# A change to a kernel

A Trainium2 kernel in Tile. Each change is traced through the code before it is run; then its result is given, and at the end why.

## The reference

~~~python
import numpy as np
import jax
import jax.numpy as jnp
def _softmax(x, axis=-1):
    return jax.nn.softmax(x, axis=axis)
def _gelu(x):
    return jax.nn.gelu(x, approximate=True)
def _silu(x):
    return jax.nn.silu(x)
def _sigmoid(x):
    return jax.nn.sigmoid(x)
def _layernorm(x, axis=-1, eps=1e-05):
    m = jnp.mean(x, axis=axis, keepdims=True)
    v = jnp.var(x, axis=axis, keepdims=True)
    return (x - m) / jnp.sqrt(v + eps)
def _scatter_add(tgt, idx, src, axis=0):
    return tgt.at[idx].add(src)
def _segment_sum(src, seg, n):
    return jax.ops.segment_sum(src, seg, n)
kernel_name = 'mk_gnn_preln_d2_gnn_r8_844b83'
def setup_inputs(seed: int=0):
    np.random.seed(seed)
    _w = jnp.asarray
    def _rec_inputs():
        import jax
        import jax.numpy as jnp
        _gk = jax.random.key(seed)
        x = -0.0002117 + 1 * jax.random.normal(jax.random.fold_in(_gk, 1), (6250, 512), jnp.float32)
        src = jax.random.randint(jax.random.fold_in(_gk, 2), (100000,), 0, 6250, jnp.int32)
        dst = jnp.minimum((6250 * jax.random.uniform(jax.random.fold_in(_gk, 3), (100000,)) ** 2.0).astype(jnp.int32), 49999)
        _o = jnp.argsort(dst, stable=True)
        src = src[_o]
        dst = dst[_o]
        edge_attr_8 = jax.random.uniform(jax.random.fold_in(_gk, 13), (100000, 8), jnp.float32, 0.0, 1)
        return (x, src, dst, edge_attr_8)
    x, src, dst, edge_attr_8 = _rec_inputs()
    def _L0_gnn_setup():
        import jax, jax.numpy as jnp
        import numpy as np
        N = 6250
        E = 100000
        IN_DIM = 512
        OUT_DIM = 64
        NUM_HEADS = 8
        NEG_SLOPE = 0.2
        key = jax.random.key(seed)
        ks = jax.random.split(key, 8)
        feat = jax.random.normal(ks[0], (N, IN_DIM), dtype=jnp.float32)
        dist = jax.random.uniform(ks[1], (E, NUM_HEADS), dtype=jnp.float32)
        src = jax.random.randint(ks[2], (E,), 0, N, dtype=jnp.int32)
        dst = jax.random.randint(ks[3], (E,), 0, N, dtype=jnp.int32)
        W = jax.random.normal(ks[4], (NUM_HEADS * OUT_DIM, IN_DIM), dtype=jnp.float32) / np.sqrt(IN_DIM)
        b = jax.random.normal(ks[5], (NUM_HEADS * OUT_DIM,), dtype=jnp.float32) * 0.01
        w_att_src = jax.random.normal(ks[6], (NUM_HEADS, OUT_DIM), dtype=jnp.float32)
        w_att_dst = jax.random.normal(ks[7], (NUM_HEADS, OUT_DIM), dtype=jnp.float32)
        return {'feat': feat, 'dist': dist, 'src': src, 'dst': dst, 'W': W, 'b': b, 'w_att_src': w_att_src, 'w_att_dst': w_att_dst}
    _L0_gnn_all = _L0_gnn_setup()
    _L0_gnn_in = {k: v for k, v in _L0_gnn_all.items() if k in ('W', 'b', 'w_att_src', 'w_att_dst')}
    del _L0_gnn_all
    def _L1_gnn_setup():
        import jax, jax.numpy as jnp
        import numpy as np
        N_NODES = 1250
        N_EDGES = 20000
        IN_DIM = 512
        OUT_DIM = 512
        LN_EPS = 1e-05
        key = jax.random.key(seed)
        k_x, k_src, k_ws, k_wn = jax.random.split(key, 4)
        x = jax.random.normal(k_x, (N_NODES, IN_DIM), dtype=jnp.float32)
        edge_src = jax.random.randint(k_src, (N_EDGES,), 0, N_NODES, dtype=jnp.int32)
        edge_dst = jnp.repeat(jnp.arange(N_NODES, dtype=jnp.int32), N_EDGES // N_NODES)
        deg = jnp.full((N_NODES,), float(N_EDGES // N_NODES), dtype=jnp.float32)
        scale = 1.0 / np.sqrt(IN_DIM)
        W_self = jax.random.normal(k_ws, (OUT_DIM, IN_DIM), dtype=jnp.float32) * scale
        W_neigh = jax.random.normal(k_wn, (OUT_DIM, IN_DIM), dtype=jnp.float32) * scale
        bias = jnp.zeros((OUT_DIM,), dtype=jnp.float32)
        gamma = jnp.ones((OUT_DIM,), dtype=jnp.float32)
        beta = jnp.zeros((OUT_DIM,), dtype=jnp.float32)
        return {'x': x, 'edge_src': edge_src, 'edge_dst': edge_dst, 'deg': deg, 'W_self': W_self, 'W_neigh': W_neigh, 'bias': bias, 'gamma': gamma, 'beta': beta}
    _L1_gnn_all = _L1_gnn_setup()
    _L1_gnn_in = {k: v for k, v in _L1_gnn_all.items() if k in ('W_self', 'W_neigh', 'bias', 'gamma', 'beta')}
    del _L1_gnn_all
    return {'x': x, 'src': src, 'dst': dst, 'edge_attr_8': edge_attr_8, 'L0_gnn_W': _L0_gnn_in['W'], 'L0_gnn_b': _L0_gnn_in['b'], 'L0_gnn_w_att_src': _L0_gnn_in['w_att_src'], 'L0_gnn_w_att_dst': _L0_gnn_in['w_att_dst'], 'L1_gnn_W_self': _L1_gnn_in['W_self'], 'L1_gnn_W_neigh': _L1_gnn_in['W_neigh'], 'L1_gnn_bias': _L1_gnn_in['bias'], 'L1_gnn_gamma': _L1_gnn_in['gamma'], 'L1_gnn_beta': _L1_gnn_in['beta']}
def reference(x, src, dst, edge_attr_8, L0_gnn_W, L0_gnn_b, L0_gnn_w_att_src, L0_gnn_w_att_dst, L1_gnn_W_self, L1_gnn_W_neigh, L1_gnn_bias, L1_gnn_gamma, L1_gnn_beta):
    import jax
    import jax.numpy as jnp
    def _L0_gnn_ref(feat, dist, src, dst, W, b, w_att_src, w_att_dst):
        import jax, jax.numpy as jnp
        import numpy as np
        N = 6250
        E = 100000
        IN_DIM = 512
        OUT_DIM = 64
        NUM_HEADS = 8
        NEG_SLOPE = 0.2
        h = jax.nn.leaky_relu(feat @ W.T + b, negative_slope=NEG_SLOPE)
        h = h.reshape(N, NUM_HEADS, OUT_DIM)
        e_src = jnp.sum(h * w_att_src, axis=-1)
        e_dst = jnp.sum(h * w_att_dst, axis=-1)
        e = jax.nn.leaky_relu(e_src[src] + e_dst[dst], negative_slope=NEG_SLOPE)
        m = jax.ops.segment_max(e, dst, num_segments=N)
        ex = jnp.exp(e - m[dst])
        s = jax.ops.segment_sum(ex, dst, num_segments=N)
        a = ex / s[dst] * dist
        msg = h[src] * a[:, :, None]
        out = jax.ops.segment_sum(msg, dst, num_segments=N)
        return out.reshape(N, NUM_HEADS * OUT_DIM)
    def _L1_gnn_ref(x, edge_src, edge_dst, deg, W_self, W_neigh, bias, gamma, beta):
        import jax, jax.numpy as jnp
        import numpy as np
        N_NODES = 1250
        N_EDGES = 20000
        IN_DIM = 512
        OUT_DIM = 512
        LN_EPS = 1e-05
        n = x.shape[0]
        h_self = jnp.einsum('nd,od->no', x, W_self)
        neigh_sum = jax.ops.segment_sum(x[edge_src], edge_dst, num_segments=n)
        neigh_mean = neigh_sum / jnp.maximum(deg, 1.0)[:, None]
        h_neigh = jnp.einsum('nd,od->no', neigh_mean, W_neigh)
        h = h_self + h_neigh + bias
        mu = jnp.mean(h, axis=-1, keepdims=True)
        var = jnp.mean(jnp.square(h - mu), axis=-1, keepdims=True)
        h = (h - mu) * jax.lax.rsqrt(var + LN_EPS)
        return h * gamma + beta
    deg = jnp.maximum(jax.ops.segment_sum(jnp.ones(dst.shape, jnp.float32), dst, num_segments=6250), 1.0)
    h = jnp.maximum(_layernorm(x, axis=-1), 0.0)
    x = x + _L0_gnn_ref(h, edge_attr_8, src, dst, L0_gnn_W, L0_gnn_b, L0_gnn_w_att_src, L0_gnn_w_att_dst)
    h = jnp.maximum(_layernorm(x, axis=-1), 0.0)
    x = x + _L1_gnn_ref(h, src, dst, deg, L1_gnn_W_self, L1_gnn_W_neigh, L1_gnn_bias, L1_gnn_gamma, L1_gnn_beta)
    return x
_drawn_inputs = setup_inputs
def setup_inputs(seed=0):
    import zlib
    import numpy as np
    out = dict(_drawn_inputs(seed))
    spreads = {'L1_gnn_bias': (0.0, 0.1), 'L1_gnn_gamma': (1.0, 0.2), 'L1_gnn_beta': (0.0, 0.1)}
    factors = {'L0_gnn_b': 8.0}
    for name, (base, spread) in spreads.items():
        noise = np.random.default_rng([zlib.crc32(name.encode()), seed]).standard_normal(out[name].shape)
        drawn = base * np.exp(spread * noise) if base else spread * noise
        out[name] = jnp.asarray(drawn.astype(out[name].dtype))
    for name, factor in factors.items():
        out[name] = (out[name] * factor).astype(out[name].dtype)
    return out
~~~

## The kernel

This version passes the check below. Parts that the changes do not touch are left out, as marked.

~~~python
from contextlib import ExitStack
import concourse.bass as bass
import concourse.tile as tile
from concourse import mybir
from concourse.bass import ds
from concourse._compat import with_exitstack
FT = mybir.dt.float32
FR = mybir.dt.float32r
I32 = mybir.dt.int32
AF = mybir.ActivationFunctionType
OP = mybir.AluOpType
AX = mybir.AxisListType
N, D, E, H = 6250, 512, 100000, 8
# ... lines 14 to 16 left out
NQ = 4
NL = 196
ES = NL * 128
T = 3
NW = 66
M = 64
LA = 2
NB = 4
KR = 9
# ... lines 26 to 33 left out
AW = 521
GRP = (4, 2, 1, 1)
CH = 10
# ... lines 37 to 39 left out
def gnn_kernel(ctx, tc, x, srcp, dstp, attrp, wt0, b0, wsrc, wdst, wts, wtn, bias1, gamma1, beta1, out):
    nc = tc.nc
    V, A, G, S, P = nc.vector, nc.scalar, nc.gpsimd, nc.sync, nc.tensor
# ... lines 43 to 51 left out
    h1_d = dram("h1_d", [NP, D])
# ... lines 53 to 55 left out
    def bank(tag, bufs=1):
        if tag == "m":
            m_[0] ^= 1
            tag, bufs = ("b", "f")[m_[0]], 1
        return ps.tile([128, 512], FT, name="ps_" + tag, tag=tag, bufs=bufs)
# ... lines 61 to 133 left out
    def load_weight(tmp, w, name, eng=A):
        raw = tmp.tile([128, 4, D], FT, name=name + "_raw", bufs=1)
# ... lines 136 to 138 left out
    def split_weight(keep, raw, name, engs=(V, V, V, V)):
        hi = keep.tile([128, 4, D], FR, name=name + "_whi")
        lo = keep.tile([128, 4, D], FR, name=name + "_wlo")
        for k in range(4):
            A.activation(hi[:, k], raw[:, k], AF.Copy)
            engs[k].tensor_tensor(out=lo[:, k], in0=raw[:, k], in1=hi[:, k].bitcast(FT), op=OP.subtract)
        return hi, lo
    def rstd_of(pool, var, width, name, dest=None, n=None):
        n = n or width
        v, y, t_ = (pool.tile([128, width], FT, name=name + "_" + c)[:, 0:n] for c in "vyt")
        V.scalar_tensor_tensor(v, var, 1.0, epsc.to_broadcast([128, n]), op0=OP.mult, op1=OP.add)
        yield
        yield from root_of(v, y, t_, dest)
        return y if dest is None else dest
    def root_of(v, y, t_, dest=None):
        A.activation(y, v, AF.Ln)
        A.activation(y, y, AF.Exp, scale=-0.5)
# ... lines 156 to 160 left out
        V.scalar_tensor_tensor(y if dest is None else dest, t_, 1.5, y, op0=OP.add, op1=OP.mult)
# ... lines 162 to 165 left out
    rpos = con.tile([128, KR], FT, name="rpos")
# ... lines 167 to 174 left out
    dpool = pro.enter_context(tc.tile_pool(name="dpool", bufs=2))
    tmp = pro.enter_context(tc.tile_pool(name="tmp", bufs=1))
# ... lines 177 to 181 left out
    def load_x(g):
        n, t0 = sizes[g], first[g]
        xg[g] = dpool.tile([128, 5, D], FT, name="xg", bufs=4)
# ... lines 185 to 194 left out
    ip = pro.enter_context(tc.tile_pool(name="ip", bufs=1))
    bqi = ip.tile([128, 3], I32, name="bqi")
    S.dma_start(bqi, bass.AP(tensor=dstp.tensor, offset=dstp.offset + 1 + E // 4, ap=[[0, 128], [E // 4, 3]]),
                allow_slow_non_contiguous=True)
# ... lines 199 to 210 left out
    def i_convert():
        A.activation(dnf, dn, AF.Copy)
        yield
        A.activation(dpf, dp, AF.Copy)
# ... lines 215 to 230 left out
    def i_starts():
        yield
        yield
        p = bank("s")
        P.matmul(p[:, 0:4], ones, cnt, start=True, stop=True)
# ... lines 236 to 252 left out
    def attr_load(c):
        nt = min(CH * T, NL - c * CH * T)
        AN[c] = attrs[0:NQ * CH * T]
        for q in range(NQ):
            S.dma_start(attrs[q * nt:(q + 1) * nt, :],
                        attrp[ds(sreg[q] + c * CH * T * 128, nt * 128), :].rearrange("(t e) h -> t (e h)", e=128))
# ... lines 259 to 264 left out
    def i_float():
        for a_, b_ in ((dnnf, dnn), (snf, sn), (dppf, dpp)):
            for q in range(0, NQ, 2):
                A.activation(a_[:, q:q + 2], b_[:, q:q + 2], AF.Copy)
                yield
    dstt = ip.tile([128, NQ, NL], FT, name="dstt")
    def i_turn(srcs, dest, f):
        p = bank("z")
        pv = p[:, 0:392].rearrange("p (q t) -> p q t", q=4)
        for q in range(NQ):
            P.transpose(pv[:, q], srcs[:, q, f], ident[0:98, 0:98])
        A.activation(dest[:, :, f * 98:f * 98 + 98], pv, AF.Copy)
        yield
    def i_pen():
# ... lines 279 to 284 left out
        for q in range(NQ):
            for f in range(2):
                S.dma_start(pen_d[q * H:q * H + H, f * ES // 2:(f + 1) * ES // 2].rearrange("h (p e) -> p h e", e=128),
                            pen[:, q, None, f].to_broadcast([98, H, 128]))
# ... lines 289 to 295 left out
    def i_base():
        V.tensor_copy(dfr, dstt[0:1, :, 0:NL:T])
        V.tensor_scalar(bmx, bhi[0:1, :], -float(M), 0.0, op0=OP.add, op1=OP.max)
        V.tensor_tensor(out=br, in0=dfr, in1=bmx.unsqueeze(2).to_broadcast([1, NQ, NW]), op=OP.min)
# ... lines 300 to 307 left out
    def i_spread():
        for row, dest in ((br, bbs), (dfr, dfb)):
            p = bank("z")
            pv = p[:, 0:NQ * NW]
            P.matmul(pv, ones[0:1, :], row.rearrange("p q w -> p (q w)"), start=True, stop=True)
            yield
            V.tensor_copy(dest.rearrange("p q w -> p (q w)"), pv)
            yield
    def i_rel():
        w = NW - 1
        for q in range(NQ):
            p_, q2 = divmod(q, 2)
            G.tensor_tensor(out=dsr[:, 0:w, p_, :, q2], in0=dstt[:, q, 0:w * T].rearrange("p (w j) -> p w j", j=T),
                            in1=bbs[:, q, 0:w].unsqueeze(2).to_broadcast([128, w, T]), op=OP.subtract)
            G.tensor_tensor(out=dsr[:, w, p_, 0:1, q2], in0=dstt[:, q, w * T:w * T + 1], in1=bbs[:, q, w:w + 1],
                            op=OP.subtract)
            yield
    def i_shift():
        for q in range(NQ):
            p_, q2 = divmod(q, 2)
            r = slice(64 * q2, 64 * q2 + 64)
            V.tensor_tensor(out=shp[r, p_, 1:NW], in0=bbs[r, q, 1:NW], in1=bbs[r, q, 0:NW - 1], op=OP.subtract)
        yield
        rf = ip.tile([128, KR - 1], FT, name="rf")
        rm = ip.tile([128, KR - 1], FT, name="rm")
        V.memset(rpos, 0.0)
        rp = rpos[:, 1:KR]
        for q in range(NQ):
            V.tensor_tensor(out=rf, in0=dfb[:, q, 1:KR], in1=bbs[:, q, 0:KR - 1], op=OP.subtract)
# ... lines 337 to 342 left out
    R = 64
    sl = {}
    def i_slot1():
        G.iota(sl_at, pattern=[[SB, 10], [1, SA_]], base=S0, channel_multiplier=0, allow_small_or_imprecise_dtypes=True)
        G.iota(spare, pattern=[[0, 16], [1, 8]], base=SPARE, channel_multiplier=0, allow_small_or_imprecise_dtypes=True)
# ... lines 348 to 382 left out
    def i_slot2():
        p = bank("s")
        P.transpose(p[0:R, 0:R], sl["key"].to_broadcast([R, R]), ident[0:R, 0:R])
# ... lines 386 to 392 left out
        p2 = bank("z")
        P.matmul(p2[0:R, 0:2], pm, sl["rk"], start=True, stop=True)
# ... lines 395 to 402 left out
    def i_slot3():
        p = bank("s")
        P.transpose(p[0:R, 0:R], sl["u"].to_broadcast([R, R]), ident[0:R, 0:R])
# ... lines 406 to 414 left out
        oh = ip.tile([R, 128], FT, name="oh_s")
        V.tensor_scalar(oh, iota[0:R, 0:128], tcol, None, op0=OP.is_equal)
        r50 = ip.tile([R, 2], FT, name="r50")
        V.scalar_tensor_tensor(oh2, oh, 1.0, spare[0:R], op0=OP.mult, op1=OP.mult, accum_out=r50[:, 1:2])
# ... lines 419 to 421 left out
        p2 = bank("z")
        P.matmul(p2[0:1, 0:128], r50[:, 0:1], oh, start=True, stop=True)
# ... lines 424 to 428 left out
    def i_flag():
        f = ip.tile([1, 8], FT, name="fl")
        n = NW - 1 - KR
# ... lines 432 to 437 left out
        V.tensor_tensor(out=wn, in0=wn, in1=b1.unsqueeze(2).to_broadcast([1, NQ, NW]), op=OP.min)
# ... lines 439 to 456 left out
        e1 = dstt[0:1, :, KR * T + LA:(NW - 1) * T:T]
        V.tensor_tensor(out=wn[:, :, 0:n], in0=e1, in1=b1.unsqueeze(2).to_broadcast([1, NQ, n]), op=OP.is_le)
        V.tensor_tensor(out=br[:, :, 0:n], in0=e1, in1=dfr[:, :, KR:NW - 1], op=OP.is_equal)
# ... lines 460 to 480 left out
    def stats(t):
# ... lines 482 to 486 left out
        if by_act(t):
            junk = dpool.tile([128, D], FT, name="junk_a", bufs=1)
            A.activation(junk, xg[g][:, i], AF.Copy, scale=-1.0 / D, accum_out=av[:, i, 0:1])
            A.activation(junk, xg[g][:, i], AF.Square, bias=av[:, i, 0:1], accum_out=av[:, i, 1:2])
# ... lines 491 to 496 left out
    def scales(g):
# ... lines 498 to 500 left out
        parts = [(mv[:, 0:sp], slice(0, sp), 1.0, -1.0)] + ([(av[:, sp:n], slice(sp, n), 1.0 / D, 1.0)] if sp < n else [])
        for m, c, f, _ in parts:
            V.scalar_tensor_tensor(v[:, c], m[:, :, 1], f, epsc.to_broadcast([128, m.shape[1]]), op0=OP.mult, op1=OP.add)
# ... lines 504 to 509 left out
    def product(pt, hi, lo, whi_, wlo_, last, stop=False):
        for k in range(4):
            for a_, w_ in ((hi, whi_), (hi, wlo_), (lo, whi_)):
                P.matmul(pt, a_[:, k], w_[:, k], start=not last[0], stop=stop and k == 3 and w_ is whi_ and a_ is lo)
                last[0] = True
    def norm(t):
        g, i = where[t]
        st["hn", t] = hn = dpool.tile([128, D], FT, name="hn")
        A.activation(hn, xg[g][:, i], AF.Identity, scale=rsg[g][:, i:i + 1], bias=nbg[g][:, i:i + 1])
    def turn(t):
        hn = st.pop(("hn", t))
        pt = bank("tb"[t % 2])
        for k in range(4):
            P.transpose(pt[:, k * 128:k * 128 + 128], hn[:, k * 128:k * 128 + 128], ident)
        hi = dpool.tile([128, 4, 128], FR, name="hi", bufs=4)
        A.activation(hi.rearrange("p k n -> p (k n)"), pt, AF.Relu)
        lo = dpool.tile([128, 4, 128], FR, name="lo", bufs=4)
# ... lines 527 to 529 left out
    def multiply(t):
# ... lines 531 to 534 left out
        P.matmul(pm, ones_r, brow0, start=False, stop=True)
        st["pm", t] = pm
    def mult(t):
        pm = st.pop(("pm", t))
        raw = dpool.tile([128, D], FT, name="raw")
        A.activation(raw, pm, AF.Copy)
        hr = dpool.tile([128, RW + H], FT, name="hr", bufs=5)
        V.scalar_tensor_tensor(hr[:, 0:D], pm, 0.2, raw, op0=OP.mult, op1=OP.max)
        pr = dpool.tile([128, 2, D], FT, name="pr", bufs=3)
        if t < NT - 2:
            G.tensor_tensor(out=pr, in0=hr[:, None, 0:D].to_broadcast([128, 2, D]), in1=watt, op=OP.mult)
            st["pr", t] = (pr, hr)
            return
        for a, (dest, c) in enumerate(((h0_d, slice(0, RW)), (ed_d, slice(RW, RW + H)))):
# ... lines 549 to 620 left out
    cb = bank("c")
# ... lines 622 to 624 left out
    kp = ctx.enter_context(tc.tile_pool(name="kp", bufs=1))
    keep = kp.tile([128, LATES + 1, D], FT, name="keep")
    lay0 = ExitStack()
    gp = lay0.enter_context(tc.tile_pool(name="gp", bufs=1))
    penb = [gp.tile([NQ * H, T * 128 + 1], FT, name=f"penb{i}") for i in range(4)]
    gbuf = gp.tile([128, NB, NQ, T, RW], FT, name="gbuf")
    lp = lay0.enter_context(tc.tile_pool(name="lp", bufs=2))
    GT, ES_, OHs, OHTs, PEN, AT, ZP, E_, PB, ET, MF, MR, NX, EX, AA, WS, WC, CS, FP, FD, RS, F9, SA, AP_ = ({} for _ in range(24))
    breg = {}
    def njof(k):
        return T if k < NW - 1 else 1
    def base(k, q):
        k -= k % GRP[q]
        if (k, q) not in breg:
            breg[k, q] = S.value_load(btab[0:1, q, k:k + 1], min_val=0, max_val=N - M)
        return breg[k, q]
    def gather(k):
        GT[k] = g_ = gbuf[:, k % NB]
        tiles = [(q, j) for q, j in TILES if j < njof(k)]
        if k >= NW - 3:
            tiles.sort(key=lambda t: t[1])
        for q, j in tiles:
            c = k * T + j
            G.indirect_dma_start(out=g_[:, q, j, :], out_offset=None, in_=h0_d,
                                 in_offset=bass.IndirectOffsetOnAxis(ap=idx[:, q, c:c + 1], axis=0))
    def attr_turn(k, h):
        c, kk = divmod(k, CH)
        if kk == CH - 3 + h // 4 and (k < 0 or (c + 1) * CH < NW):
            c += 1
            nt = min(CH * T, NL - c * CH * T)
            if h == 0:
# ... lines 656 to 662 stand in the diff
                AN.pop(c)
    def attr_copy(k, h):
        if h in AP_:
            pv = AP_.pop(h)
            A.activation(AT[k // CH + 1][:, h:h + 4, 0:pv.shape[2]], pv, AF.Copy)
    def ed_tile(k, p):
        return edb[k // GRP[1] % 3 if p == 0 else 3 + k % 3]
    def load_edges(k):
        n = njof(k) * 128
        for p in (1, 0):
            if p == 0 and k % GRP[1]:
                continue
            eb = ed_tile(k, p)
            for q2 in range(2):
                S.dma_start(eb[64 * q2:64 * q2 + 64, (2 * p + q2) * H:(2 * p + q2 + 1) * H], ed_d[ds(base(k, 2 * p + q2), M), :])
        PEN[k] = pn = penb[k % 4]
        S.dma_start(pn[:, 0:n + 1], pen_d[:, k * T * 128:k * T * 128 + n + 1])
    def onehot(k, bufs=5):
        nj = njof(k)
        OHs[k] = oh = lp.tile([128, 2, T, 2, M], FT, name="oh", bufs=bufs)
        if nj == T:
            V.tensor_tensor(out=oh.rearrange("p a j b n -> p (a j b) n"),
                            in0=c_iota[:, None, :].to_broadcast([128, 4 * T, M]),
                            in1=dsr[:, k].rearrange("p a j b -> p (a j b)").unsqueeze(2).to_broadcast([128, 4 * T, M]),
                            op=OP.is_equal)
        else:
            for p in range(2):
                V.tensor_tensor(out=oh[:, p, 0], in0=c_iota[:, None, :].to_broadcast([128, 2, M]),
                                in1=dsr[:, k, p, 0, :].unsqueeze(2).to_broadcast([128, 2, M]), op=OP.is_equal)
    def carry_sel(k, dt=FT):
        CS[k] = cs = lp.tile([128, 2, 128], dt, name="cs")
        V.tensor_tensor(out=cs, in0=c_kj[:, None, :].to_broadcast([128, 2, 128]),
                        in1=shp[:, :, k:k + 1].to_broadcast([128, 2, 128]), op=OP.is_equal)
    def front_turn(k, p):
        if p == 0:
            OHTs[k] = lp.tile([128, 2, T * 128], FT, name="oht")
        FP[k, p] = pt = bank("t")
        for j in range(njof(k)):
            P.transpose(pt[:, j * 128:j * 128 + 128], OHs[k][:, p, j].rearrange("e b n -> e (b n)"), ident)
    def front_copy(k, p):
        n = njof(k) * 128
        A.activation(OHTs[k][:, p, 0:n], FP.pop((k, p))[:, 0:n], AF.Copy)
    def front_dst(k):
        n = njof(k) * 128
        oht = OHTs.pop(k)
        ZP[k] = z = bank("z")
        for p in range(2):
            P.matmul(z[0:NQ * H, 0:n], ed_tile(k, p), oht[:, p, 0:n], start=(p == 0), stop=False, skip_group_check=True)
    def parts(k, i):
        return range(0, min(LA, njof(k))) if i == 0 else range(LA, njof(k))
    def soft_src(k, i):
        for j in parts(k, i):
            P.matmul(ZP[k][0:NQ * H, j * 128:j * 128 + 128], ES_[k, i][:, j - i * LA], ident, start=False, stop=True,
                     skip_group_check=True)
        ES_.pop((k, i), None)
    def soft_pick(k, i):
        js = parts(k, i)
        if js:
            ES_[k, i] = es = lp.tile([128, (LA, T - LA)[i], NQ * H], FT, name=f"es{i}")
            A.activation(es[:, 0:len(js)].rearrange("p j (q h) -> p j q h", q=NQ),
                         GT[k][:, :, js[0]:js[-1] + 1, D:RW].rearrange("p q j h -> p j q h"), AF.Copy)
    def soft_copy(k):
        n = njof(k) * 128
        E_[k] = e = lp.tile([NQ * H, T * 128], FT, name="e")
        A.activation(e[:, 0:n], ZP[k][0:NQ * H, 0:n], AF.Copy)
    def max_before(k):
        n = njof(k) * 128
# ... lines 730 to 732 left out
    def max_ahead(k):
        n = min(LA, njof(k)) * 128
        NX[k] = nx = lp.tile([NQ * H, LA * 128], FT, name="nx", bufs=1)
        V.tensor_tensor_scan(nx[:, n - 1::-1], PEN[k][:, n:0:-1], ZP[k][0:NQ * H, n - 1::-1], ms[0:NQ * H], op0=OP.add,
                             op1=OP.max)
    def max_all(k):
        n = njof(k) * 128
        MR[k] = mr = lp.tile([NQ * H, T * 128], FT, name="mr")
        V.tensor_tensor_scan(mr[:, n - 1::-1], PEN.pop(k)[:, n:0:-1], MF[k][:, n - 1::-1],
                             NX.pop(k + 1)[:, 0:1] if k + 1 < NW else ms[0:NQ * H], op0=OP.add, op1=OP.max)
        MF.pop(k - 1, None)
        MR.pop(k - 2, None)
    def soft_turn(k, i):
        if i == 0:
            PB[k] = bank("b")
        pb = PB[k][:, 0:2 * T * NQ * H].rearrange("p (i j c) -> p i j c", i=2, j=T)
        src = (E_, MR)[i][k]
        for j in range(njof(k)):
            P.transpose(pb[:, i, j], src[:, j * 128:j * 128 + 128], ident[0:NQ * H, 0:NQ * H])
    def soft_back(k):
        ET[k] = t_ = lp.tile([128, 2, T * NQ * H], FT, name="et")
        w = njof(k) * NQ * H
        A.activation(t_[:, :, 0:w], PB[k][:, 0:2 * T * NQ * H].rearrange("p (i w) -> p i w", i=2)[:, :, 0:w], AF.Copy)
        E_.pop(k)
    def leaky(k):
        w = njof(k) * NQ * H
# ... lines 759 to 761 left out
    def soft_sub(k):
        e, m = (ET[k][:, i, 0:njof(k) * NQ * H] for i in range(2))
        V.tensor_tensor(out=e, in0=e, in1=m, op=OP.subtract)
    def soft_exp(k):
        nj = njof(k)
        EX[k] = ex = exs[k % 2]
        e = ET.pop(k)[:, 0].rearrange("p (j q h) -> p j q h", j=T, q=NQ)
        A.activation(ex[:, 0:nj, :, 0:H], e[:, 0:nj], AF.Exp)
    def weigh(k):
        nj = njof(k)
        AA[k] = aa = c_aa[:, k % 2 * 96:k % 2 * 96 + 96].rearrange("p (j q h) -> p j q h", j=T, q=NQ)
        c, kk = divmod(k, CH)
        nt = min(CH * T, NL - c * CH * T)
        at = AT[c][:, :, 0:NQ * nt].rearrange("p h (q t) -> p t q h", q=NQ)
        V.tensor_tensor(out=aa[:, 0:nj], in0=EX[k][:, 0:nj, :, 0:H], in1=at[:, kk * T:kk * T + nj], op=OP.mult)
        if nj == T:
            A2[k] = a2 = lp.tile([128, T, NQ, H], FT, name="aa")
            j0 = 0 if k in IDLE else T - 1
            V.tensor_copy(a2[:, j0:T], aa[:, j0:T])
    def fac_leaky(k):
        FD[k] = fd = lp.tile([NQ * H, 4], FT, name="fd")
        for i, c in enumerate((MR[k - 1][:, T * 128 - 1:T * 128], MR[k][:, 0:1])):
            V.scalar_tensor_tensor(fd[:, i:i + 1], c, 0.2, c, op0=OP.mult, op1=OP.max)
    def fac_sub(k):
        fd = FD[k]
        V.tensor_scalar(fd[:, 2:3], fd[:, 0:1], fd[:, 1:2], 0.0, op0=OP.subtract, op1=OP.min)
    def fac_exp(k):
        A.activation(FD[k][:, 3:4], FD[k][:, 2:3], AF.Exp)
    def fac_rows(k):
        RS[k] = rs = lp.tile([NQ * H, 256], FT, name="rsel", bufs=1)
        V.tensor_scalar(rs, iota[0:NQ * H], rpos[0:NQ * H, k:k + 1], None, op0=OP.is_equal)
    def fac_diag(k):
        V.tensor_scalar(rhsf[k % 2][0:NQ * H, 0:H], diag[0:NQ * H, 0:H], FD.pop(k)[:, 3:4], None, op0=OP.mult)
    def fac_spread(k):
        FP[k] = pv = bank("b")[:, 0:32].rearrange("p (a c) -> p a c", a=2)[:, :, 0:H + 1]
        rs = RS.pop(k)
        for p in range(2):
# ... lines 799 to 805 stand in the diff
        V.tensor_tensor(out=f9[:, :, 0:H + 1], in0=FP.pop(k), in1=f9[:, :, H + 1:H + 2].to_broadcast([128, 2, H + 1]),
                        op=OP.add)
    def rescale(k):
        f9 = F9.pop(k)
        WC[k] = wc = lp.tile([128, 2, AW], FT, name="wc", bufs=1)
        ws = WS[k - 1]
        V.tensor_tensor(out=wc[:, :, 0:D].rearrange("p a (h d) -> p a h d", h=H),
                        in0=ws[:, :, 0:D].rearrange("p a (h d) -> p a h d", h=H),
                        in1=f9[:, :, 0:H].unsqueeze(3).to_broadcast([128, 2, H, D // H]), op=OP.mult)
        V.tensor_tensor(out=wc[:, :, D:AW], in0=ws[:, :, D:AW], in1=f9[:, :, 0:H + 1], op=OP.mult)
    BK, SV, A2 = {}, {}, {}
    IDLE = (NW - 3, NW - 2)
    def message(k, p, i):
        if i < njof(k) - (njof(k) == T and not (p and k in IDLE)):
            eng = G if p and i and k in IDLE else V
            q = slice(2 * p, 2 * p + 2)
            x4 = GT[k][:, q, i, 0:D].rearrange("p b (h d) -> p b h d", h=H)
            eng.tensor_tensor(out=x4, in0=x4, in1=(AA if eng is V else A2)[k][:, i, q].unsqueeze(3).to_broadcast([128, 2, H, D // H]),
                              op=OP.mult)
    def message_part(k):
        if njof(k) == T:
            x3 = GT[k][:, 0, T - 1, 0:D // 2].rearrange("p (h d) -> p h d", d=D // H)
            V.tensor_tensor(out=x3, in0=x3, in1=AA[k][:, T - 1, 0, 0:H // 2].unsqueeze(2).to_broadcast([128, H // 2, D // H]),
                            op=OP.mult)
    def message_act(k, p, i):
        if njof(k) == T and p and k in IDLE:
            if i == 0:
                message(k, p, T - 1)
        elif njof(k) == T:
            q2, h0 = divmod(4 * i, H)
            for h in range(h0, h0 + 4):
                x_ = GT[k][:, 2 * p + q2, T - 1, h * 64:h * 64 + 64]
                A.activation(x_, x_, AF.Copy, scale=A2[k][:, T - 1, 2 * p + q2, h:h + 1])
# ... lines 839 to 863 stand in the diff
    def evac(k, p):
        w, sv = BK.pop((k, p)), SV[k]
        if p == 0:
# ... lines 867 to 873 stand in the diff
    acc_st = {}
    def store(k, p, acc, width):
        for q2 in range(2):
            q = 2 * p + q2
            if k % GRP[q] == GRP[q] - 1 or k == NW - 1:
                i_ = S.dma_start(acc[ds(base(k, q), M), :], WS[k][64 * q2:64 * q2 + 64, p, 0:width])
                for qq in range(q):
                    if (k, qq) in acc_st:
# ... lines 882 to 889 stand in the diff
            for o in others:
                tc.declare_no_dep(i_.ins, o.ins, reason="rows of another slot")
            others.append(i_)
            S.nop()
    def slot_load(s, r=None):
        if r is None:
            r = S.value_load(tab[0:1, s:s + 1], min_val=0, max_val=NP - 128)
        sa = lp.tile([128, AW], FT, name="sa0")
        S.dma_start(sa, acc0_d[ds(r, 128), :])
        sx = lp.tile([128, D], FT, name="sx", bufs=3) if s + 1 != LATE[0] else keep[:, LATES]
        S.dma_start(sx, x[ds(r, 128), :])
        SA[s] = (r, sa, sx)
    def residual(s, sa, sx, engs=(V, V)):
        sa3 = sa[:, 0:D].rearrange("p (h d) -> p h d", h=H)
        rec = slc[:, s, 0:H]
        if engs[0] is V:
            rec = c_rec[:, 0:H]
            V.tensor_copy(rec, slc[:, s, 0:H])
        engs[0].tensor_tensor(out=sa3, in0=sa3, in1=rec.unsqueeze(2).to_broadcast([128, H, D // H]), op=OP.mult)
        yield
        engs[1].tensor_tensor(out=sx, in0=sx, in1=sa[:, 0:D], op=OP.add)
        yield
    def slot_run(s, engs=(V, V)):
        r, sa, sx = SA.pop(s)
        V.tensor_scalar(slc[:, s, 0:H + 1], sa[:, D:AW], 1.0, None, op0=OP.max)
        yield
        V.reciprocal(slc[:, s, 0:H + 1], slc[:, s, 0:H + 1])
        yield
        yield from residual(s, sa, sx, engs)
        s6 = lp.tile([128, 6], FT, name="s6_0")
        V.bn_stats(s6, sx)
        yield
        mv = lp.tile([128, 2], FT, name="mv_0")
        V.bn_aggr(mv, s6)
        yield
        y = yield from rstd_of(lp, mv[:, 1:2], 1, "s0", slc[:, s, 9:10])
        V.scalar_tensor_tensor(slc[:, s, 10:11], mv[:, 0:1], -1.0, y, op0=OP.mult, op1=OP.mult)
        yield
        A.activation(sx, sx, AF.Relu, scale=y, bias=slc[:, s, 10:11])
        if s + 1 == LATE[0]:
            DONE.append((r, sx))
        else:
            S.dma_start(h1_d[ds(r, 128), :], sx)
# ... lines 933 to 943 stand in the diff
            f(k, *a)
    def later(f, end=NW):
        return lambda k, *a: f(k, *a) if 0 < k < end else None
    def evac1(k):
        evac(k, 1)
        for p in range(2):
            store(k, p, acc0_d, AW)
    def evac0(k):
        evac(k, 0)
    tail = len(SLOT)
    def slot(w):
# ... lines 955 to 988 stand in the diff
            if name[0:2] == "AT":
                (attr_copy if name[3:] else attr_turn)(k, 4 * int(name[2]))
            elif name == "S":
                step(sl_)
            elif name == "L":
                step(last)
            else:
                d, f, *a = STEPS[name]
                when(k + d, f, *a)
        if NW - 6 < k <= NW - 2:
# ... lines 999 to 1006 stand in the diff
    run(last)
    for r, hs in DONE:
        S.dma_start(h1_d[ds(r, 128), :], hs)
    DONE.clear()
    lmv = lp.tile([128, LATES, 2], FT, name="lmv", bufs=1)
    LHALF = (range(0, 4), range(4, LATES))
    def late_part(i):
        return slc[:, LATE[i[0]]:LATE[i[-1]] + 1]
    def late_ones(i):
        c = late_part(i)[:, :, 0:H + 1]
        V.tensor_scalar(c, late_sa[:, i[0]:i[-1] + 1, D:AW], 1.0, None, op0=OP.max)
        V.reciprocal(c, c)
    def late_mult(i):
        sa = late_sa[:, i]
        if i % 3 == 2:
            for h in range(H):
                c = slice(h * 64, h * 64 + 64)
                A.activation(sa[:, c], sa[:, c], AF.Copy, scale=slc[:, LATE[i], h:h + 1])
        else:
            step(residual(LATE[i], sa, keep[:, i], (G, G)))
# ... lines 1027 to 1036 left out
    def late_relu(i):
        sa, c = late_sa[:, i], slc[:, LATE[i]]
        A.activation(sa[:, 0:D], keep[:, i], AF.Relu, scale=c[:, 9:10], bias=c[:, 10:11])
        apart(S.dma_start(h1_d[ds(ROW[LATE[i]], 128), :], sa[:, 0:D]), LATE[i], late0)
# ... lines 1041 to 1074 left out
    def gather1(k):
        for p in range(2):
            GT[k, p] = g_ = g1.tile([128, 2, T, D], FT, name="g")
            for j in range(njof(k)):
                for q2 in range(2):
                    c = k * T + j
                    G.indirect_dma_start(out=g_[:, q2, j, :], out_offset=None, in_=h1_d[0:NT * 128, :],
                                         in_offset=bass.IndirectOffsetOnAxis(ap=idx[:, 2 * p + q2, c:c + 1], axis=0))
    lay1 = ExitStack()
    wp1 = ctx.enter_context(tc.tile_pool(name="wp1", bufs=1))
    g1 = lay1.enter_context(tc.tile_pool(name="gp1", bufs=5))
    own1 = wp1.tile([128, LATES, D], FT, name="own1")
    small = lay1.enter_context(tc.tile_pool(name="small1", bufs=5))
    with tc.tile_pool(name="raw1", bufs=1) as tmp:
# ... lines 1089 to 1098 left out
    lp = lay1.enter_context(tc.tile_pool(name="lp1", bufs=2))
    WS.clear()
    HL = {}
    s_ = [0]
    def bank_s():
        s_[0] = (s_[0] + 1) % 3
        return bank("s") if s_[0] == 0 else bank("w", 2)
    def add_up1(k, p, j):
        if j >= njof(k):
            return
        if j == 0:
            BK[p] = bank_s()
        for q2 in range(2):
            P.matmul(BK[p][64 * q2:64 * q2 + 64, :], OHs[k][:, p, j, q2], GT[k, p][:, q2, j, :], start=(j == 0),
                     stop=False, skip_group_check=True)
    def finish1(k, p):
        w = BK.pop(p)
        if k:
            for part in HL.pop((k - 1, p)):
                P.matmul(w, CS[k][:, p], part, start=False, stop=True, skip_group_check=True)
        BK[k, p] = w
        GT.pop((k, p))
        if p:
            OHs.pop(k)
            CS.pop(k, None)
    def evac1_(k, p):
        if p == 0:
            WS[k] = lp.tile([128, 2, D], FT, name="ws")
        A.activation(WS[k][:, p], BK.pop((k, p)), AF.Copy)
        store(k, p, acc1_d, D)
        if p:
            WS.pop(k - 2, None)
    def carry_split(k, p):
        hi = lp.tile([128, D], FR, name=f"chi{p}", bufs=1)
        lo = lp.tile([128, D], FR, name=f"clo{p}", bufs=1)
        V.tensor_copy(hi, WS[k][:, p])
        V.tensor_tensor(out=lo, in0=WS[k][:, p], in1=hi.bitcast(FT), op=OP.subtract)
        HL[k, p] = (hi, lo)
    def slot1_load(s, r=None):
        if r is None:
# ... lines 1139 to 1141 left out
        sx = lp.tile([128, D], FT, name="sx1", bufs=4)
# ... lines 1143 to 1150 left out
    def own_place(s):
        n = s - LATE[0]
        return own1[:, n] if n >= 0 else keep[:, LATES] if n == -1 else attrs[:, (n + 3) * D:(n + 4) * D]
    def own_run(s):
# ... lines 1155 to 1161 left out
        pm = bank("m", 2)
        product(pm, hi, lo, wsh, wsl, [False])
        P.matmul(pm, ones_r, rows1, start=False, stop=True)
# ... lines 1165 to 1167 left out
        A.activation(own, pm, AF.Copy)
        yield
    def parts_of(i):
        return [lp.tile([128, 4, 128], FR, name=f"{n_}{i}", bufs=1) for n_ in ("hi", "lo")]
    def turn_on(src, tag):
        pt = bank(tag)
        for k in range(4):
            P.transpose(pt[:, k * 128:k * 128 + 128], src[:, k * 128:k * 128 + 128], ident)
        return pt
    def halves(pt, hi, lo):
        A.activation(hi.rearrange("p k n -> p (k n)"), pt, AF.Copy)
        V.tensor_tensor(out=lo.rearrange("p k n -> p (k n)"), in0=pt, in1=hi.rearrange("p k n -> p (k n)").bitcast(FT),
                        op=OP.subtract)
    def slot1_pre(s):
# ... lines 1182 to 1188 left out
        A.activation(hs, sx, AF.Relu, scale=slc[:, s, 9:10], bias=slc[:, s, 10:11])
# ... lines 1190 to 1196 left out
    def slot1_mean(s):
        sa = SA[s][3]
        if s not in OWN:
            A.activation(sa, sa, AF.Copy, scale=slc[:, s, 8:9])
    def slot1_run(s):
        r, hs, sx, sa = SA.pop(s)
        pts, parts = [], []
        for src, tag in ((hs, "t"), (sa, "z")):
            if src is not None:
# ... lines 1206 to 1211 left out
        pm = bank("m", 2)
# ... lines 1213 to 1217 left out
        if s not in OWN:
            P.matmul(pm, ones_r, rows1, start=False, stop=True)
# ... lines 1220 to 1235 left out
        A.activation(o, pm, AF.Identity, scale=y, bias=nb)
        eng = G if LATE[0] - 2 <= s < LATE[0] else V
# ... lines 1238 to 1247 left out
    NLATE = len(LATE)
# ... lines 1249 to 1255 left out
    def late_sums(i):
        s = LATE[i]
# ... lines 1258 to 1262 left out
    def late_turn(i):
        v = LT[i]
        v["hi"], v["lo"] = parts_of(i % 2)
        v["pt"] = pt = bank("tz"[i % 2])
        for k in range(4):
            P.transpose(pt[:, k * 128:k * 128 + 128], v["y"][:, k * 128:k * 128 + 128], ident)
        A.activation(v["hi"].rearrange("p k n -> p (k n)"), pt, AF.Copy)
# ... lines 1270 to 1273 left out
    def late_product(i):
        v = LT[i]
        v["pm"] = bank("w", 2)
        product(v["pm"], v["hi"], v["lo"], wnh, wnl, [False], True)
    lmv, lrs, lnb = (small.tile([128, NLATE, c], FT, name=n_, bufs=1) for n_, c in (("lmv", 2), ("lrs", 1), ("lnb", 1)))
# ... lines 1279 to 1285 left out
    def late_scales(g):
        c = slice(g[0], g[-1] + 1)
        yield from rstd_of(small, lmv[:, c, 1], NLATE, "lt", lrs[:, c, 0], n=len(g))
        V.scalar_tensor_tensor(lnb[:, c, 0], lmv[:, c, 0], -1.0, lrs[:, c, 0], op0=OP.mult, op1=OP.mult)
    def late_norm(i):
        v = LT[i]
        A.activation(v["y"], v["y"], AF.Identity, scale=lrs[:, i], bias=lnb[:, i])
# ... lines 1293 to 1302 left out
    for k in range(5):
        for q in range(NQ):
            base(k, q)
    def at(w, f):
        if slot(w) is not None:
            return f(slot(w))
        return none()
    free = [k for k in range(1, NW) if slot(k - 2) is None]
    own_at = dict(zip(free, [*LATE, *range(NS - LATES - 3, NS - LATES)]))
    def early(w, f):
        return at(w, f) if slot(w) not in LATE else none()
    last, ends = none(), none()
    for k in range(-1, NW - 1):
# ... lines 1316 to 1318 left out
        sl_ = own_run(own_at[k]) if k in own_at else early(k - 2, slot1_run)
        pre = early(k, slot1_pre)
        when(k - 1, evac1_, 0)
        early(k - 2, slot1_mean)
        step(sl_)
        when(k, add_up1, 0, 0)
        step(ends)
        when(k - 1, carry_split, 0)
        step(last)
        step(ends)
        when(k, add_up1, 0, 1)
        step(ends)
        when(k + 1, onehot, 3)
# ... lines 1332 to 1334 left out
        when(k, add_up1, 0, 2)
        step(ends)
        when(k, finish1, 0)
        step(sl_)
        run(ends)
        put_out()
        when(k - 1, evac1_, 1)
        early(k - 1, slot1_sums)
        when(k, add_up1, 1, 0)
        when(k - 1, carry_split, 1)
        when(k + 1, carry_sel, FR)
        when(k, add_up1, 1, 1)
        when(k, add_up1, 1, 2)
        step(sl_)
        run(pre)
        when(k, finish1, 1)
# ... lines 1351 to 1353 left out
        last, ends = sl_, last
        if k >= 0:
            when(k + 3, gather1)
    k = NW - 1
    sl_ = early(k - 2, slot1_run)
# ... lines 1359 to 1371 left out
    step(sl_)
    step(last)
    step(sl_)
    step(last)
    step(sl_)
# ... lines 1377 to 1379 left out
    step(sl_)
    step(sl_)
    for i in range(-1, NLATE + 2):
        late(late_turn, i + 1)
        g = [t_ for t_ in TOGETHER if t_[-1] == i - 2]
        sc = late_scales(g[0]) if g else none()
# ... lines 1386 to 1393 left out
        if i < 2:
            for _ in range(0 if i < 0 else 9):
                step(sl_)
# ... lines 1397 to 1405 left out
    lp = ctx.enter_context(tc.tile_pool(name="lp2", bufs=2))
    fv = nc.values_load(flag[0:1, 0:1], min_val=0, max_val=1)
    with tc.If(fv > 0):
        NE = -(-E // 128)
        mx_d = dram("mx_d", [NT * 128, H])
        rows = lp.tile([128, AW], FT, name="grow", bufs=1)
        V.memset(rows, 0.0)
        low = lp.tile([128, H], FT, name="glow", bufs=1)
# ... lines 1414 to 1423 left out
        def ends(r):
# ... lines 1425 to 1430 left out
            pt = bank("t")
            P.transpose(pt[:, 0:128], df.to_broadcast([128, 128]), ident)
# ... lines 1433 to 1443 left out
        def add_rows(acc, ix, eq, src, width):
            cur = lp.tile([128, AW], FT, name="gcur")
            fetch(cur[:, 0:width], acc, ix[:, 1:2])
            w = bank("w", 2)
            P.matmul(w, eq, src[:, 0:D], start=True, stop=True)
            V.tensor_tensor(out=cur[:, 0:D], in0=cur[:, 0:D], in1=w, op=OP.add)
            if width > D:
                w2 = bank("s")
                P.matmul(w2[:, 0:width - D], eq, src[:, D:width], start=True, stop=True)
                V.tensor_tensor(out=cur[:, D:width], in0=cur[:, D:width], in1=w2[:, 0:width - D], op=OP.add)
            put(acc, ix[:, 1:2], cur[:, 0:width])
        with tc.For_i(0, NE * 128, 128) as r:
# ... lines 1456 to 1461 left out
            for h in range(H):
                pz = bank("z")
                P.transpose(pz[:, 0:128], e[:, h:h + 1].to_broadcast([128, 128]), ident)
# ... lines 1465 to 1470 left out
        with tc.For_i(0, NE * 128, 128) as r:
# ... lines 1472 to 1476 left out
            ms_ = lp.tile([128, AW], FT, name="gms")
            A.activation(ms_[:, D:D + H], e, AF.Exp)
            V.memset(ms_[:, D + H:AW], 1.0)
# ... lines 1480 to 1482 left out
            V.tensor_tensor(out=ms_[:, 0:D].rearrange("p (h d) -> p h d", h=H),
                            in0=hg[:, 0:D].rearrange("p (h d) -> p h d", h=H),
                            in1=ga.unsqueeze(2).to_broadcast([128, H, D // H]), op=OP.mult)
            add_rows(acc0_d, ix, eq, ms_, AW)
        with tc.For_i(0, NT * 128, 128) as r:
            slot_load(NS, r)
            run(slot_run(NS))
# ... lines 1490 to 1494 left out
        with tc.For_i(0, NT * 128, 128) as r:
            slot_load(NS, r)
            run(slot_run(NS))
# ... lines 1498 to 1529 left out
~~~

## The check

Each version is built for the chip and then run in the instruction-level simulator with its race detector on. The run must end, and the outputs must be finite and agree with the reference within bounds. A version can fail by a data race, a semaphore race, a deadlock, NaN or inf, wrong values, a read of memory that it has not written, or a refusal by the build. The simulator fills memory that was never written with NaN and refuses most reads of bytes that still belong to an earlier tile. Tile gives a tile its slot at its first write; tiles of one tag take their slots in the order in which the code first writes them, while other ready work may be reordered; a deadlock over slots is found when the kernel is built.

## Change 1, to the kernel above

~~~diff
--- before.py
+++ after.py
@@ -656,7 +656,7 @@
                 AT[c] = lp.tile([128, H, NQ * CH * T], FT, name="at")
                 AT.pop(c - 2, None)
             av = AN[c].rearrange("t (e h) -> t h e", h=H)
-            AP_[h] = pv = bank("sf"[(k - 1) % 2])[:, 0:4 * NQ * nt].rearrange("p (h t) -> p h t", h=4)
+            AP_[h] = pv = bank("sf"[k % 2])[:, 0:4 * NQ * nt].rearrange("p (h t) -> p h t", h=4)
             for i in range(4):
                 P.transpose(pv[:, i], av[0:NQ * nt, h + i], ident[0:NQ * nt, 0:NQ * nt])
             if h:
@@ -799,7 +799,7 @@
             P.matmul(pv[:, p], rs[:, p * 128:p * 128 + 128], rhsf[k % 2][0:NQ * H], start=(p == 0), stop=True,
                      skip_group_check=True)
     def fac_rest(k):
-        F9[k] = f9 = lp.tile([128, 2, H + 2], FT, name="f9")
+        F9[k] = f9 = lp.tile([128, 2, H + 2], FT, name="f9", bufs=3)
         V.tensor_scalar(f9[:, :, H + 1], FP[k][:, :, H], -1.0, 1.0, op0=OP.mult, op1=OP.add)
     def fac_all(k):
         f9 = F9[k]
@@ -839,25 +839,26 @@
     def add_up(k, p, j):
         if j >= njof(k):
             return
-        oh, ex, g_ = OHs[k], EX[k], GT[k]
+        oh, g_ = OHs[k], GT[k]
         if j == 0:
             BK[p] = bank("w", 2)
-            if p == 0:
-                SV[k] = bank("sf"[k % 2])[:, 0:32].rearrange("p (a c) -> p a c", a=2)[:, :, 0:H + 1]
-        w, sv = BK[p], SV[k]
+        w = BK[p]
         for q2 in range(2):
             r = slice(64 * q2, 64 * q2 + 64)
             P.matmul(w[r, :], oh[:, p, j, q2], g_[:, 2 * p + q2, j, 0:D], start=(j == 0), stop=False, skip_group_check=True)
-        for q2 in range(2):
-            r = slice(64 * q2, 64 * q2 + 64)
-            P.matmul(sv[r, p], oh[:, p, j, q2], ex[:, j, 2 * p + q2], start=(j == 0 and p == 0), stop=False,
-                     skip_group_check=True)
+    def add_ones(k):
+        oh, ex = OHs[k], EX[k]
+        SV[k] = sv = bank("sf"[k % 2])[:, 0:64].rearrange("p (a b c) -> p a b c", a=2, b=2)[:, :, :, 0:H + 1]
+        for p in range(2):
+            for j in range(njof(k)):
+                P.matmul(sv[:, p], oh[:, p, j].rearrange("e b n -> e (b n)"), ex[:, j, 2 * p:2 * p + 2], start=(j == 0 and p == 0),
+                         stop=False, skip_group_check=True)
     def finish(k, p):
         w, sv = BK.pop(p), SV[k]
         if k:
             c = WC[k] if k < KR else WS[k - 1]
             P.matmul(w, CS[k][:, p], c[:, p, 0:D], start=False, stop=True, skip_group_check=True)
-            P.matmul(sv[:, p], CS[k][:, p], c[:, p, D:AW], start=False, stop=True, skip_group_check=True)
+            P.matmul(sv[:, p], CS[k][:, p], c[:, p, None, D:AW].to_broadcast([128, 2, H + 1]), start=False, stop=True, skip_group_check=True)
         BK[k, p] = w
         if p:
             GT.pop(k)
@@ -867,7 +868,9 @@
             WS[k] = lp.tile([128, 2, AW], FT, name="ws")
         A.activation(WS[k][:, p, 0:D], w, AF.Copy)
         if p:
-            A.activation(WS[k][:, :, D:AW], sv, AF.Copy)
+            for q2 in range(2):
+                r = slice(64 * q2, 64 * q2 + 64)
+                A.activation(WS[k][r, :, D:AW], sv[r, :, q2], AF.Copy)
             for d_ in (OHs, EX, AA, A2, SV, WC, CS):
                 d_.pop(k, None)
             WS.pop(k - 2, None)
@@ -882,8 +885,8 @@
                         tc.declare_no_dep(i_.ins, acc_st[k, qq].ins, reason="rows of another stream")
                 acc_st[k, q] = i_
                 S.nop()
-            if k + 5 < NW:
-                base(k + 5, q)
+            if k + 6 < NW:
+                base(k + 6, q)
     late0, late1, DONE = [], [], []
     def apart(i_, s, others):
         if s in LATE:
@@ -933,11 +936,11 @@
     def none():
         return iter(())
     TILES = [(int(t[0]), int(t[1])) for t in """
-    10 01 11 20 00 21 12 22 02 32 30 31
+    00 10 01 11 20 30 02 12 21 31 22 32
     """.split()]
     for q in range(NQ):
         base(0, q)
-    for k in range(NB - 1):
+    for k in range(NB):
         gather(k)
     def when(k, f, *a):
         if 0 <= k < NW:
@@ -955,34 +958,34 @@
         return (SLOT.get(w) if w < NW else tail + w - NW if w - NW < TS else None) if w >= 0 else None
     LATE = list(range(NS - LATES, NS))
     STEPS = dict(
-        FT0=(4, front_turn, 0), FT0c=(4, front_copy, 0), FT1=(3, front_turn, 1), FT1c=(3, front_copy, 1),
-        FD=(3, front_dst), ECa=(3, soft_pick, 0), SSa=(3, soft_src, 0), ECb=(2, soft_pick, 1), SSb=(2, soft_src, 1), EZ=(2, soft_copy), SCF=(2, max_before), NX=(2, max_ahead),
+        FT0=(3, front_turn, 0), FT0c=(3, front_copy, 0), FT1=(3, front_turn, 1), FT1c=(3, front_copy, 1),
+        FD=(3, front_dst), ECa=(2, soft_pick, 0), SSa=(2, soft_src, 0), ECb=(2, soft_pick, 1), SSb=(2, soft_src, 1), EZ=(2, soft_copy), SCF=(2, max_before), NX=(2, max_ahead),
         SCR=(1, max_all), TE=(1, soft_turn, 0), TM=(1, soft_turn, 1), CM=(1, soft_back), LM=(1, leaky),
         SUB=(1, soft_sub), EXP=(1, soft_exp), AA=(1, weigh),
         FL=(1, later(fac_leaky, KR)), FDf=(1, later(fac_sub, KR)), FX=(1, later(fac_exp, KR)), RS=(1, later(fac_rows, KR)),
         RH=(1, later(fac_diag, KR)), PF=(1, later(fac_spread, KR)), F9a=(1, later(fac_rest, KR)), F9b=(1, later(fac_all, KR)),
-        RESC=(0, later(rescale, KR)), D0c=(0, message_part), D0a=(0, message, 0, 0), D0b=(0, message, 0, 1), D1a=(0, message, 1, 0),
+        RESC=(-1, later(rescale, KR)), D0c=(0, message_part), D0a=(0, message, 0, 0), D0b=(0, message, 0, 1), D1a=(0, message, 1, 0),
         D1b=(0, message, 1, 1),
-        A00=(0, add_up, 0, 0), A01=(0, add_up, 0, 1), A02=(0, add_up, 0, 2),
-        A10=(0, add_up, 1, 0), A11=(0, add_up, 1, 1), A12=(0, add_up, 1, 2), C0=(0, finish, 0), C1=(0, finish, 1),
-        EV0=(0, evac0), EV1=(-1, evac1), OH=(4, onehot), CS=(0, later(carry_sel)))
+        SV=(-1, add_ones), A00=(-1, add_up, 0, 0), A01=(-1, add_up, 0, 1), A02=(-1, add_up, 0, 2),
+        A10=(-1, add_up, 1, 0), A11=(-1, add_up, 1, 1), A12=(-1, add_up, 1, 2), C0=(-1, finish, 0), C1=(-1, finish, 1),
+        EV0=(-1, evac0), EV1=(-2, evac1), OH=(3, onehot), CS=(-1, later(carry_sel)))
     STEPS.update({f"H{p}{i}": (0, message_act, p, i) for p in range(2) for i in range(4) if p or i})
     ORDER = """
-    FT1 D0a S H02 S S D1a H10 A00 D0b H01 TE S H11 S NX S EV1 SCR A01 S TM FL D0c RS OH H03 S CS ECb SSb A10 FDf FT1c
-    FX H12 CM D1b RESC L A02 C0 RH AT0 EZ LM H13 SCF SUB EXP AT0c AT1 EV0 S A11 S PF FT0 F9a S ECa AT1c F9b S A12 AA
-    FT0c S FD SSa C1
+    D0a OH ECa S SV H02 EV1 H01 S SSa ECb A00 D1a S NX S RESC SSb SCR S TE FT0 FT0c S A10 H10 D0b A01 TM S FL EZ SCF S
+    D0c RS CM H03 S CS A11 FDf FX H11 LM D1b L SUB RH AT0 FT1 FT1c H12 EXP S A02 S C0 PF EV0 AT0c AT1 F9a S A12 H13
+    AT1c F9b AA S FD C1
     """.split()
     def late_x(i):
         ROW[LATE[i]] = r = S.value_load(tab[0:1, LATE[i]:LATE[i] + 1], min_val=0, max_val=NP - 128)
         S.dma_start(keep[:, i], x[ds(r, 128), :])
     last = none()
     ROW = {}
-    for k in range(-4, NW + 1):
-        sl_ = slot_run(slot(k - 3)) if slot(k - 3) is not None and slot(k - 3) not in LATE else none()
+    for k in range(-4, NW + 2):
+        sl_ = slot_run(slot(k - 4)) if slot(k - 4) is not None and slot(k - 4) not in LATE else none()
         c, kk = divmod(k, CH)
         when(k + 4, load_edges)
-        if slot(k - 2) is not None and slot(k - 2) not in LATE:
-            slot_load(slot(k - 2))
+        if slot(k - 3) is not None and slot(k - 3) not in LATE:
+            slot_load(slot(k - 3))
         if kk == CH - 6 and 0 <= k and (c + 1) * CH < NW:
             attr_load(c + 1)
         for name in ORDER:
@@ -999,8 +1002,8 @@
             for i in range(2 * (k - NW + 5), min(2 * (k - NW + 6), LATES)):
                 late_x(i)
         last = sl_
-        if k >= -1:
-            when(k + NB, gather)
+        if k >= 1:
+            when(k + NB - 1, gather)
     late_sa = gbuf[:, (NW - 4) % NB].rearrange("p q j r -> p (q j r)")[:, 0:LATES * AW].rearrange("p (i c) -> p i c", c=AW)
     for i, s_ in enumerate(LATE):
         S.dma_start(late_sa[:, i], acc0_d[ds(ROW[s_], 128), :])
~~~

### Trace

1. The hunks in order.
   - `attr_turn`: bank tag "sf"[(k-1)%2] becomes "sf"[k%2].
   - `fac_rest`: `f9` gets bufs=3.
   - `add_up`: loses the count matmuls. New `add_ones` writes `SV[k]` in bank "sf"[k%2], 64 columns viewed (a b c)=(2,2,16) and cut to 9.
   - `finish`: the carry moving operand is broadcast to [128,2,9].
   - `evac`: two half-partition copies of `sv`.
   - `store`: looks ahead with `base(k + 6, q)`.
   - `TILES` is reordered, and the prologue gathers NB windows.
   - `STEPS`, `ORDER`: accumulation moves to k-1, `EV1` to k-2, `OH`/`FT0` to k+3, `ECa`/`SSa` to k+2.
   - The loop runs to NW+1, slots shift by one, and the gather becomes k+NB-1 from k>=1.

2. Attribute bank. Does AT0 at iteration k meet a live `SV`? At k=7, `SV(6)` holds tag "s". `SV(5)` held "f", and `EV1` at k=7 copies it out early in `ORDER`. AT0 takes "f", AT0c reads it, and `SV(7)` at k=8 takes "f" after that copy. AT1 at k=8 takes "s", which `EV1` emptied of `SV(6)`. The first trip, k=-3, gives -3%2=1, tag "f", with no `SV` live. Every tile's readers precede the next first write.

3. `add_ones` shapes. `oh[:, p, j]` flattens to [128,128]. `ex[:, j, 2p:2p+2]` is [128,2,9], and so is `sv[:, p]`. Output columns are 0-8 and 16-24 for p=0, 32-40 and 48-56 for p=1. Each output row (b,n) holds sums for both streams of the pair; the wanted ones have q2=b, which `evac` reads as `sv[r, :, q2]` on rows 64*q2. Off-diagonal sums are finite and never read.

4. Accumulate bits. Start is set only at j=0, p=0. The Trainium skill's PSUM page says the flag clears the bits of the whole bank over the written quadrants, here all four. So p=1, j=0 overwrites and later j add. `finish` adds with start=False to columns already written. Its operand `c[:, p, None, D:AW]` is [128,1,9], broadcast to 2; row (b,n) gets the same carried value in both copies, so the diagonal has what the old form gave. SBUF is a legal moving source, and both sides are fp32.

5. `exs[k % 2]` is a fixed buffer. Does `EXP` for k+1 overwrite window k-1 before `SV` reads it? At k=5 `SV` reads EX[4] from exs[0], and `EXP` writes EX[6] into exs[0]. In `ORDER`, `SV` is the fifth name and `EXP` comes much later; all three j are read at once in `add_ones`. Tile orders the write after the read. The count column is left alone, since `EXP` writes 0:H only.

6. `gbuf` slots. The prologue fills 0 to 3 with windows 0 to 3. At the end of k=1, `gather(4)` takes slot 0; C1 at k=1 was `finish(0,1)`, with all six `add_up(0)` before it. Middle: k=30 gathers 33 into slot 1, where window 29 has just finished. Last: k=62 gathers 65 into slot 1, after window 61. Readers: `ECa` at k=2 picks window 4, gathered at the end of k=1. `message(k)` runs at iteration k and `add_up(k)` at k+1, so all scaling precedes use. `late_sa` is slot 62%4=2; window 62 finished at k=63. The new `TILES` has 12 distinct pairs.

7. One-hot tiles. bufs=5. At k, `OH` writes k+3 over k-2, whose last matmul was in iteration k-1. It precedes `FT0` and `FT1` of k+3. `FT0` creates `OHTs` before `FT1` writes, and `FD` comes after both copies. Each "t" tile is copied before the next.

8. Softmax chain. `FD` at k-1 makes ZP[k+2]. In iteration k the order is ECa, SSa, ECb, NX, SSb, EZ, SCF, then FD for k+3 on "z". NX reads columns 0-255, which SSa completed. SCR pops NX(k+2) after it is made. TE and TM follow SCR, CM follows both, then LM, SUB, EXP, AA. On "b", PF comes after CM and F9b reads it before the next TE. FL, FDf, FX, RH, RS all precede PF.

9. Accumulators. Tag "w" has 2 slots. At k, A00(k-1) uses the slot of BK[k-2,0], copied by EV0 in k-1; A10(k-1) uses that of BK[k-2,1], copied by EV1 before A00. No cycle arises, since EV1 needs only the previous iteration's C1. C0 precedes EV0, and CS(k-1) precedes C0.

10. `WS` and rescale. RESC(k-1) reads WS[k-2], completed by EV1(k-2) ahead of RESC. F9[k-1] was made in iteration k-2; three slots cover the two live plus a spare. `WC` with bufs=1 is written after C1 of the previous trip. EV0(k-1) puts WS[k-1] over WS[k-3], whose stores were issued and whose carry was read in iteration k-1. `WS.pop(k-2)` inside evac1 leaves WS[k] for `finish(k+1)`.

11. Ends. At k=66, C1 handles window 65; at k=67, EV1 handles 65. Is any slot lost? Old last trip k=66 ran slot(63) and loaded nothing; new k=67 does the same. Window w is stored at w+2 and loaded at w+3, after its store. `ORDER` still has 13 S and one L, so each generator gets the same step count. Every name in `STEPS` stands in `ORDER`.

12. `base(k + 6, q)`. `load_edges(k+6)` at iteration k+2 already made it, so in the first loop nothing changes. In layer 1 the preload covers 0 to 4, and the store of window 0 asks for 6. Is window 5 missing? `base` loads on demand, so store(5) gets its own value for q=2,3, while q=0,1 round down to 4. Registers live one iteration longer, roughly two more values; the Trainium skill does not say how many registers there are.

13. Edge tiles. At k, load k+4 writes edb[3+(k+1)%3], last read for k+1 by FD in k-2. `penb[k%4]` was last read by SCR in k-1. `A2` and both `c_aa` halves alternate and are read within iteration k, before AA writes k+1 to the other. `f9` grows by one tile of 80 bytes of data, a small growth.

14. Weighing. No fault was found. The riskiest new access is `add_ones` on the two-deep `exs` one iteration late, closed by `SV` preceding `EXP` in `ORDER`. Next is the shared "sf" bank, closed by `EV1` preceding AT0. What remains is register pressure and unprinted space totals. The forecast is that the version passes.

Verdict before the run: it passes the check (chance of passing: 83 in 100).

### Result

The version passed the check.

## Why change 1 passed

A near version produced NaN or inf:

~~~text
NonfiniteError: h1_d has 59904 nan elements, 91.40625% of the runs that the gather moves
~~~

From that version to this one:

~~~diff
--- before.py
+++ after.py
@@ -972,7 +972,7 @@
     STEPS.update({f"H{p}{i}": (0, message_act, p, i) for p in range(2) for i in range(4) if p or i})
     ORDER = """
-    D0a OH ECa S SV H02 EV1 H01 SSa ECb A00 D1a NX S RESC SSb SCR TE FT0 FT0c S A10 H10 D0b A01 TM S FL EZ SCF D0c RS
-    CM H03 S CS A11 FDf FX H11 LM D1b L SUB RH AT0 FT1 FT1c H12 EXP A02 S C0 PF EV0 AT0c AT1 F9a S A12 H13 AT1c F9b AA
-    S FD C1
+    D0a OH ECa S SV H02 EV1 H01 S SSa ECb A00 D1a S NX S RESC SSb SCR S TE FT0 FT0c S A10 H10 D0b A01 TM S FL EZ SCF S
+    D0c RS CM H03 S CS A11 FDf FX H11 LM D1b L SUB RH AT0 FT1 FT1c H12 EXP S A02 S C0 PF EV0 AT0c AT1 F9a S A12 H13
+    AT1c F9b AA S FD C1
     """.split()
     def late_x(i):
~~~

The pass depends on every `slot_run` generator but the final one reaching `S.dma_start(h1_d[ds(r, 128), :], sx)` before it is dropped. The loop resumes each generator once per `S`, then once per `L` of the next trip, since `last = sl_` replaces it; only the final one is finished by `run(last)`. The new `ORDER` has 13 `S` and one `L`, as the old one had: 14 resumes.

The near version had 8 `S` and one `L`: 9 resumes. Printed yields of `slot_run`, `residual` and `rstd_of` make 8, and `yield from root_of` implies at least one more in left-out lines. So 10 or more resumes are needed, and the store of `h1_d` is never issued. The differing lines change only the number of `S`. The message fits: 59904 elements are 117 rows of 512, out of 65536, so 117 of 128 gathered rows were unwritten. This rule comes from the code; the message confirms the symptom.

The move itself holds for separate reasons. `SV` stands before `EXP`, which refills `exs[k % 2]`. `EV1` empties a count bank before `AT0` or `AT1` takes its tag. `gather(k+3)` follows `A12` of window k-1, the last reader of that `gbuf` slot.

On a chip. No chip run of this version is shown, and a pass in the simulator leaves that open.

The trace in hindsight. Step 11 decided the point on which the near version failed: "`ORDER` still has 13 S and one L" recounts correctly for both orders, and the last trip at k=67 matches the old k=66. Steps 2, 5, 6, 9 and 10 close the reused banks, `exs`, `gbuf` and `WS`, and their numbers recount. Step 14 ranks `add_ones` as the riskiest access and omits the step count. Step 12's "roughly two more values" is an estimate, and the space totals were never formed; the pass settles both for the build. The yields inside `root_of` are left out, so the exact margin over 14 resumes stays open.

To carry over. When a hand-written schedule that steps generators is rewritten, count the resumes each generator gets before its name is reassigned, against its yields up to its final store; a dropped generator silently loses that store.
